# Split first tile between two PSUM banks, with reordered second-turn loads and a reordered Vector-engine tail

A Trainium2 kernel in raw Bass, reviewed for correctness before it was run.

## The reference

~~~python
import numpy as np
import jax
import jax.numpy as jnp
def _softmax(x, axis=-1):
    return jax.nn.softmax(x, axis=axis)
def _gelu(x):
    return jax.nn.gelu(x, approximate=True)
def _silu(x):
    return jax.nn.silu(x)
def _sigmoid(x):
    return jax.nn.sigmoid(x)
def _layernorm(x, axis=-1, eps=1e-05):
    m = jnp.mean(x, axis=axis, keepdims=True)
    v = jnp.var(x, axis=axis, keepdims=True)
    return (x - m) / jnp.sqrt(v + eps)
def _scatter_add(tgt, idx, src, axis=0):
    return tgt.at[idx].add(src)
def _segment_sum(src, seg, n):
    return jax.ops.segment_sum(src, seg, n)
kernel_name = 'mk_cond_resid_d2_seqx_r4_1a746b'
def setup_inputs(seed: int=0):
    np.random.seed(seed)
    _w = jnp.asarray
    def _rec_inputs():
        import jax
        import jax.numpy as jnp
        _rk = jax.random.key(seed)
        x = -7.109e-05 + 0.9999 * jax.random.normal(jax.random.fold_in(_rk, 1), (32, 64, 512), jnp.float32)
        _lenS = 64 - jax.random.randint(jax.random.fold_in(_rk, 7), (32,), 0, max(1, 64 // 4) + 1, jnp.int32)
        _lenS2 = 64 - jax.random.randint(jax.random.fold_in(_rk, 8), (32,), 0, max(1, 64 // 4) + 1, jnp.int32)
        itok_B_1_198 = jax.random.randint(jax.random.fold_in(_rk, 11), (32,), 1, 199, jnp.int32)
        itok_B_0_6 = jax.random.randint(jax.random.fold_in(_rk, 12), (32,), 0, 7, jnp.int32)
        return (x, itok_B_1_198, itok_B_0_6)
    x, itok_B_1_198, itok_B_0_6 = _rec_inputs()
    def _L0_cond_setup():
        import jax, jax.numpy as jnp
        import numpy as np
        B, C, T = (128, 64, 512)
        S, D = (200, 64)
        key = jax.random.key(seed)
        k1, k2, k3 = jax.random.split(key, 3)
        x = jax.random.normal(k1, (B, C, T), dtype=jnp.float32)
        conditions = jax.random.randint(k2, (B,), 0, S, dtype=jnp.int64)
        weights = jax.random.normal(k3, (S, C, D), dtype=jnp.float32) / jnp.sqrt(jnp.float32(C))
        return {'x': x, 'conditions': conditions, 'weights': weights}
    _L0_cond_all = _L0_cond_setup()
    _L0_cond_in = {k: v for k, v in _L0_cond_all.items() if k in ('weights',)}
    del _L0_cond_all
    def _L1_cond_setup():
        import jax, jax.numpy as jnp
        import numpy as np
        B, T, D_IN, D_OUT = (16, 512, 512, 512)
        N_ADAPTERS, RANK = (8, 16)
        key = jax.random.key(seed)
        k_x, k_w, k_a, k_b, k_s, k_idx = jax.random.split(key, 6)
        x = jax.random.normal(k_x, (B, T, D_IN), dtype=jnp.float32)
        W = jax.random.normal(k_w, (D_OUT, D_IN), dtype=jnp.float32) * (1.0 / np.sqrt(D_IN))
        A = jax.random.normal(k_a, (N_ADAPTERS, RANK, D_IN), dtype=jnp.float32) * 0.02
        Bm = jax.random.normal(k_b, (N_ADAPTERS, D_OUT, RANK), dtype=jnp.float32) * 0.02
        scalings = jnp.ones((N_ADAPTERS,), dtype=jnp.float32)
        adapter_idx = jax.random.randint(k_idx, (B,), 0, N_ADAPTERS, dtype=jnp.int32)
        return {'x': x, 'W': W, 'A': A, 'Bm': Bm, 'scalings': scalings, 'adapter_idx': adapter_idx}
    _L1_cond_all = _L1_cond_setup()
    _L1_cond_in = {k: v for k, v in _L1_cond_all.items() if k in ('W', 'A', 'Bm', 'scalings')}
    del _L1_cond_all
    return {'x': x, 'itok_B_1_198': itok_B_1_198, 'itok_B_0_6': itok_B_0_6, 'L0_cond_weights': _L0_cond_in['weights'], 'L1_cond_W': _L1_cond_in['W'], 'L1_cond_A': _L1_cond_in['A'], 'L1_cond_Bm': _L1_cond_in['Bm'], 'L1_cond_scalings': _L1_cond_in['scalings']}
def reference(x, itok_B_1_198, itok_B_0_6, L0_cond_weights, L1_cond_W, L1_cond_A, L1_cond_Bm, L1_cond_scalings):
    import jax
    import jax.numpy as jnp
    def _L0_cond_ref(x, conditions, weights):
        import jax, jax.numpy as jnp
        import numpy as np
        B, C, T = (128, 64, 512)
        S, D = (200, 64)
        w = weights[conditions]
        return jnp.einsum('bct,bcd->bdt', x, w)
    def _L1_cond_ref(x, W, A, Bm, scalings, adapter_idx):
        import jax, jax.numpy as jnp
        import numpy as np
        B, T, D_IN, D_OUT = (16, 512, 512, 512)
        N_ADAPTERS, RANK = (8, 16)
        H = jnp.einsum('btd,od->bto', x, W)
        A_b = A[adapter_idx]
        B_b = Bm[adapter_idx]
        s_b = scalings[adapter_idx]
        xa = jnp.einsum('btd,brd->btr', x, A_b)
        delta = jnp.einsum('btr,bor->bto', xa, B_b)
        delta = jax.lax.stop_gradient(delta * s_b[:, None, None])
        return H + delta
    x = x + _L0_cond_ref(x, itok_B_1_198, L0_cond_weights)
    x = x + _L1_cond_ref(x, L1_cond_W, L1_cond_A, L1_cond_Bm, L1_cond_scalings, itok_B_0_6)
    return x
_drawn_inputs = setup_inputs
def setup_inputs(seed=0):
    import zlib
    import numpy as np
    out = dict(_drawn_inputs(seed))
    spreads = {'L1_cond_scalings': (1.0, 0.2)}
    factors = {}
    for name, (base, spread) in spreads.items():
        noise = np.random.default_rng([zlib.crc32(name.encode()), seed]).standard_normal(out[name].shape)
        drawn = base * np.exp(spread * noise) if base else spread * noise
        out[name] = jnp.asarray(drawn.astype(out[name].dtype))
    for name, factor in factors.items():
        out[name] = (out[name] * factor).astype(out[name].dtype)
    return out
~~~

## The kernel before

This version passed the check below.

~~~python
from contextlib import ExitStack
import concourse.bass as bass
from concourse import mybir
def adapted_residual_kernel(nc, x, indices, w0, w_t, a_t, b_t, scalings, b_parts, out):
    fp32 = mybir.dt.float32
    fp32r = mybir.dt.float32r
    int32 = mybir.dt.int32
    ALU = mybir.AluOpType
    ACT = mybir.ActivationFunctionType
    ds = bass.ds
    SAMPLES, C, T = x.shape
    P = 128
    PER = P // C
    TILES = SAMPLES // PER
    PAIRS = TILES // 2
    K = T // P
    ADAPTERS, RANK, OUT = b_t.shape
    AC = PER * RANK
    ROW = AC + OUT + AC
    HALF = (OUT + AC) // 2
    GROUPS = 4
    BANK = 512
    TURN = 6
    WARM_UP = 18
    FIRST = (AC, 0)
    OUT0 = (HALF, HALF - AC)
    SKIP0 = (0, AC)
    LOW_RANK_AT = ((1, HALF - AC), (0, 0))
    ctx = ExitStack()
    with ctx:
        def sb(name, shape, dt):
            return ctx.enter_context(nc.sbuf_tensor(name, shape, dt))
        def ps(name, shape):
            return ctx.enter_context(nc.psum_tensor(name, shape, fp32))
        def sem(name):
            return ctx.enter_context(nc.semaphore(name))
        index_sb = sb("index_sb", [1, 2, SAMPLES], int32)
        x_sb = sb("x_sb", [P, 2, T], fp32)
        w0_sb = sb("w0_sb", [P, 2, P], fp32)
        ident = sb("ident", [P, P], fp32)
        w_raw = sb("w_raw", [P, K, OUT], fp32)
        moving = sb("moving", [P, 2, K, ROW], fp32r)
        a_raw = sb("a_raw", [P, ADAPTERS, K * RANK], fp32)
        a_table = sb("a_table", [P, ADAPTERS, 2, K * RANK], fp32r)
        scale_sb = sb("scale_sb", [P, 1], fp32)
        b_raw = sb("b_raw", [P, OUT], fp32)
        b_split = sb("b_split", [P, 2, OUT], fp32r)
        b_table = sb("b_table", [C, ADAPTERS, OUT], fp32)
        b_stack = sb("b_stack", [P, 2, OUT], fp32r)
        y_high = sb("y_high", [P, 2, K * P], fp32r)
        y_low = sb("y_low", [P, 2, K * P], fp32r)
        warm = sb("warm", [1, 2], fp32)
        mask = sb("mask", [P, AC], fp32)
        low_rank = sb("low_rank", [P, AC], fp32)
        low_rank_split = sb("low_rank_split", [P, P], fp32r)
        low_rank_t = sb("low_rank_t", [P, 2, P], fp32r)
        out_sb = sb("out_sb", [P, TILES, OUT], fp32)
        y_ps = [ps(f"y_ps{i}", [P, K * P]) for i in range(2)]
        acc_ps = [[ps(f"acc_ps{i}_{j}", [P, BANK]) for j in range(2)] for i in range(2)]
        turn_ps = ps("turn_ps", [P, P])
        warm_ps = ps("warm_ps", [P, P])
        index_loaded = sem("index_loaded")
        tile_loaded = [sem("even_tile_loaded"), sem("odd_tile_loaded")]
        w_loaded = [sem(f"w_loaded{i}") for i in range(2)]
        a_loaded = sem("a_loaded")
        b_loaded = sem("b_loaded")
        w0_cleared = sem("w0_cleared")
        ident_step = sem("ident_step")
        ident_ready = sem("ident_ready")
        warm_ready = sem("warm_ready")
        mask_ready = sem("mask_ready")
        split_cleared = sem("split_cleared")
        w_diag = sem("w_diag")
        w_high_ready = sem("w_high_ready")
        w_low_ready = sem("w_low_ready")
        a_high_ready = sem("a_high_ready")
        a_ready = sem("a_ready")
        b_high_ready = sem("b_high_ready")
        b_low_ready = sem("b_low_ready")
        b_part_stored = [sem("b_high_stored"), sem("b_low_stored")]
        b_table_loaded = [sem("b_table_loaded"), sem("b_table_twins_loaded")]
        w0_ready = sem("w0_ready")
        a_cols_ready = sem("a_cols_ready")
        b_stack_ready = sem("b_stack_ready")
        b_twins_ready = sem("b_twins_ready")
        last_bank0_done = sem("last_bank0_done")
        y_done = sem("y_done")
        y_high_ready = sem("y_high_ready")
        y_low_ready = sem("y_low_ready")
        main_done = sem("main_done")
        low_rank_done = sem("low_rank_done")
        masked = sem("masked")
        split_high = sem("split_high")
        split_ready = sem("split_ready")
        turned = sem("turned")
        low_rank_ready = sem("low_rank_ready")
        acc_done = sem("acc_done")
        out0_ready = sem("out0_ready")
        out1_ready = sem("out1_ready")
        stored = sem("stored")
        LOADED = 16 * (1 + PER)
        block = ctx.enter_context(nc.Block())
        def read_indices(eng, kind, t, count):
            _, values = nc.values_load_multi_w_load_instructions(
                index_sb[0:1, kind, ds(PER * t, PER)], engines=(eng.engine,), min_val=0, max_val=count - 1)
            return values
        @block.sync
        def _(sync):
            sync.dma_start(index_sb[:], indices.rearrange("(a i) n -> a i n", a=1)).then_inc(index_loaded, 16)
            def load_x(t, odd):
                sync.dma_start(x_sb[:, odd, :], x[ds(PER * t, PER), :, :].rearrange("s c l -> (s c) l"),
                               ).then_inc(tile_loaded[odd], 16)
            def w0_of(t):
                return read_indices(sync, 0, t, w0.shape[0])
            def load_w0(which, odd):
                for s in range(PER):
                    sync.dma_start(w0_sb[s * C:(s + 1) * C, odd, s * C:(s + 1) * C],
                                   w0[ds(which[s], 1), :, :].rearrange("a c d -> (a c) d"),
                                   ).then_inc(tile_loaded[odd], 16)
            load_x(0, 0)
            sync.wait_ge(index_loaded, 16)
            sync.wait_ge(w0_cleared, 1)
            load_w0(w0_of(0), 0)
            load_x(1, 1)
            load_w0(w0_of(1), 1)
            sync.dma_start(b_raw[:], b_t.rearrange("a r n -> (a r) n")).then_inc(b_loaded, 16)
            sync.dma_start(scale_sb[:], scalings.rearrange("(a n) -> a n", n=1).to_broadcast([ADAPTERS, RANK]),
                           ).then_inc(b_loaded, 16)
            second = [w0_of(2), w0_of(3)]
            for odd in range(2):
                sync.wait_ge(y_done, 1 + odd)
                load_w0(second[odd], odd)
                load_x(2 + odd, odd)
            for twins in range(2):
                for part in range(2):
                    sync.wait_ge(b_part_stored[part], 16)
                    g = 2 * twins + part
                    sync.dma_start(b_table[g * RANK:(g + 1) * RANK, :, :], b_parts[part].rearrange("a r n -> r a n"),
                                   ).then_inc(b_table_loaded[twins], 16)
            with sync.Fori(2, PAIRS) as n:
                for odd in range(2):
                    sync.wait_ge(y_done, 2 * n + odd - 1)
                    load_x(2 * n + odd, odd)
                    load_w0(w0_of(2 * n + odd), odd)
            last, odd = TILES - 1, 1
            sync.wait_ge(out1_ready, TILES)
            sync.dma_start(out[PER * last:, :, OUT0[odd]:].rearrange("s c l -> (s c) l"),
                           out_sb[:, last, OUT0[odd]:]).then_inc(stored, 16)
        @block.gpsimd
        def _(pool):
            nc.gpsimd.memset(ident[:], 0.0).then_inc(ident_step, 1)
            nc.gpsimd.memset(w0_sb[:], 0.0).then_inc(w0_cleared, 1)
            pool.wait_ge(ident_step, 1)
            nc.gpsimd.affine_select(out=ident[:], in_=ident[:], compare_op=ALU.not_equal, fill=1.0,
                                    base=0, pattern=[[-1, P]], channel_multiplier=1).then_inc(ident_ready, 1)
            pool.wait_ge(ident_ready, 1)
            def add_identity(turn, odd):
                pool.wait_ge(tile_loaded[odd], LOADED * (turn + 1))
                nc.gpsimd.tensor_tensor(out=w0_sb[:, odd, :], in0=w0_sb[:, odd, :], in1=ident[:],
                                        op=ALU.add).then_inc(w0_ready, 1)
            def adapters_of(t):
                return read_indices(pool, 1, t, ADAPTERS)
            def take_a(which, t, odd, first=False):
                at = 0 if odd else AC + OUT
                if not first:
                    pool.wait_ge(main_done, t - 1)
                for s in range(PER):
                    dst = moving[:, :, :, at + s * RANK:at + (s + 1) * RANK].rearrange("p h k r -> p (h k) r")
                    src = a_table[:, ds(which[s], 1), :, :].rearrange("p a h (k r) -> p (a h k) r", k=K)
                    nc.gpsimd.tensor_copy(dst, src.bitcast(fp32)).then_inc(a_cols_ready, 1)
            pool.wait_ge(index_loaded, 16)
            first = [adapters_of(0), adapters_of(1)]
            add_identity(0, 0)
            pool.wait_ge(a_ready, 1)
            take_a(first[0], 0, 0, first=True)
            add_identity(0, 1)
            take_a(first[1], 1, 1, first=True)
            with pool.Fori(1, PAIRS) as n:
                add_identity(n, 0)
                take_a(adapters_of(2 * n), 2 * n, 0)
                add_identity(n, 1)
                take_a(adapters_of(2 * n + 1), 2 * n + 1, 1)
        @block.scalar
        def _(act):
            def load_w(j):
                act.dma_start(w_raw[:, 2 * j:2 * j + 2, :],
                              w_t[2 * j * P:2 * (j + 1) * P, :].rearrange("(k p) n -> p k n", p=P),
                              ).then_inc(w_loaded[j], 16)
            load_w(0)
            act.dma_start(a_raw[:], a_t).then_inc(a_loaded, 16)
            load_w(1)
            act.wait_ge(warm_ready, 1)
            nc.scalar.activation(warm[0:1, 1:2], warm[0:1, 0:1], ACT.Copy)
            def high_of_y(t, odd):
                act.wait_ge(y_done, t + 1)
                nc.scalar.activation(y_high[:, odd, :], y_ps[odd][:], ACT.Copy).then_inc(y_high_ready, 1)
            def copy_bank0(t, odd):
                act.wait_ge(acc_done, t + 1)
                nc.scalar.activation(
                    out_sb[:, ds(t, 1), 0:OUT0[odd]].rearrange("p a n -> p (a n)"),
                    acc_ps[odd][0][:, SKIP0[odd]:SKIP0[odd] + OUT0[odd]], ACT.Copy).then_inc(out0_ready, 1)
            def store(t):
                act.wait_ge(out1_ready, t + 1)
                act.wait_ge(out0_ready, t + 1)
                act.dma_start(out[ds(PER * t, PER), :, :].rearrange("(a s) c l -> (s c) a l", a=1),
                              out_sb[:, ds(t, 1), :]).then_inc(stored, 16)
            for k in range(K):
                act.wait_ge(w_diag, k + 1)
                nc.scalar.activation(moving[:, 0, k, AC:AC + OUT], w_raw[:, k, :], ACT.Copy).then_inc(w_high_ready, 1)
            high_of_y(0, 0)
            def store_b(part):
                act.dma_start(b_parts[part].rearrange("a r n -> (a r) n"),
                              b_split[:, part, :].bitcast(fp32)).then_inc(b_part_stored[part], 16)
            act.wait_ge(b_loaded, 16 * 2)
            nc.scalar.activation(b_split[:, 0, :], b_raw[:], ACT.Copy, scale=scale_sb[:, 0:1]).then_inc(b_high_ready, 1)
            act.wait_ge(b_high_ready, 1)
            store_b(0)
            act.wait_ge(b_low_ready, 1)
            store_b(1)
            high_of_y(1, 1)
            first = [read_indices(act, 1, t, ADAPTERS) for t in range(2)]
            high_of_y(2, 0)
            act.wait_ge(b_table_loaded[0], 16 * 2)
            for t in range(2):
                for s in range(PER):
                    nc.scalar.activation(b_stack[s * C + C // 2:(s + 1) * C, t, :],
                                         b_table[0:C // 2, ds(first[t][s], 1), :].rearrange("p a n -> p (a n)"),
                                         ACT.Copy).then_inc(b_twins_ready, 1)
            copy_bank0(0, 0)
            high_of_y(3, 1)
            copy_bank0(1, 1)
            with act.Fori(1, PAIRS - 1) as n:
                high_of_y(2 * n + 2, 0)
                store(2 * n - 2)
                copy_bank0(2 * n, 0)
                high_of_y(2 * n + 3, 1)
                store(2 * n - 1)
                copy_bank0(2 * n + 1, 1)
            store(TILES - 4)
            store(TILES - 3)
            copy_bank0(TILES - 2, 0)
            store(TILES - 2)
            last, odd = TILES - 1, 1
            act.wait_ge(last_bank0_done, 1)
            nc.scalar.activation(out_sb[:, last, 0:OUT0[odd]],
                                 acc_ps[odd][0][:, SKIP0[odd]:SKIP0[odd] + OUT0[odd]],
                                 ACT.Copy).then_inc(out0_ready, 1)
            act.wait_ge(out0_ready, TILES)
            act.dma_start(out[PER * last:, :, 0:OUT0[odd]].rearrange("s c l -> (s c) l"),
                          out_sb[:, last, 0:OUT0[odd]]).then_inc(stored, 16)
            act.wait_ge(stored, 16 * (TILES + 1))
        @block.vector
        def _(dve):
            nc.vector.memset(warm[:], 0.0).then_inc(warm_ready, 1)
            nc.vector.memset(mask[:], 0.0).then_inc(mask_ready, 1)
            nc.vector.memset(low_rank_split[:].bitcast(fp32), 0.0).then_inc(split_cleared, 1)
            dve.wait_ge(mask_ready, 1)
            for s in range(PER):
                nc.vector.memset(mask[s * C:(s + 1) * C, s * RANK:(s + 1) * RANK], 1.0).then_inc(mask_ready, 1)
            def low_of_y(t, odd):
                dve.wait_ge(y_high_ready, t + 1)
                nc.vector.tensor_tensor(out=y_low[:, odd, :], in0=y_ps[odd][:],
                                        in1=y_high[:, odd, :].bitcast(fp32),
                                        op=ALU.subtract).then_inc(y_low_ready, 1)
            def low_rank_part(t, odd):
                bank, at = LOW_RANK_AT[odd]
                dve.wait_ge(low_rank_done, t + 1)
                nc.vector.tensor_tensor(out=low_rank[:], in0=acc_ps[odd][bank][:, at:at + AC], in1=mask[:],
                                        op=ALU.mult).then_inc(masked, 1)
                parts = low_rank_split[:].rearrange("p (s h b r) -> p h s b r", s=PER, b=2, h=2)
                whole = low_rank[:].rearrange("p (s b r) -> p s b r", s=PER, b=1).to_broadcast([P, PER, 2, RANK])
                dve.wait_ge(masked, t + 1)
                nc.vector.tensor_copy(parts[:, 0], whole).then_inc(split_high, 1)
                dve.wait_ge(split_high, t + 1)
                nc.vector.tensor_tensor(out=parts[:, 1], in0=whole, in1=parts[:, 0].bitcast(fp32),
                                        op=ALU.subtract).then_inc(split_ready, 1)
            def take_turned(t, odd):
                dve.wait_ge(turned, t + 1)
                nc.vector.tensor_copy(low_rank_t[:, odd, :], turn_ps[:]).then_inc(low_rank_ready, 1)
            def copy_bank1(t, odd):
                dve.wait_ge(acc_done, t + 1)
                nc.vector.tensor_copy(out_sb[:, ds(t, 1), OUT0[odd]:OUT].rearrange("p a n -> p (a n)"),
                                      acc_ps[odd][1][:, 0:OUT - OUT0[odd]]).then_inc(out1_ready, 1)
            def adapters_of(t):
                return read_indices(dve, 1, t, ADAPTERS)
            def take_b(which, odd, rows=C):
                for s in range(PER):
                    nc.vector.tensor_copy(b_stack[s * C:s * C + rows, odd, :],
                                          b_table[0:rows, ds(which[s], 1), :].rearrange("p a n -> p (a n)"),
                                          ).then_inc(b_stack_ready, 1)
            def low_of_w(k):
                dve.wait_ge(w_high_ready, k + 1)
                nc.vector.tensor_tensor(out=moving[:, 1, k, AC:AC + OUT], in0=w_raw[:, k, :],
                                        in1=moving[:, 0, k, AC:AC + OUT].bitcast(fp32),
                                        op=ALU.subtract).then_inc(w_low_ready, 1)
            def add_diagonal(j):
                dve.wait_ge(w_loaded[j], 16)
                for k in (2 * j, 2 * j + 1):
                    diag = w_raw[:, k, k * P:(k + 1) * P]
                    nc.vector.tensor_tensor(out=diag, in0=diag, in1=ident[:], op=ALU.add).then_inc(w_diag, 1)
            dve.wait_ge(ident_ready, 1)
            dve.wait_ge(index_loaded, 16)
            first = [adapters_of(0), adapters_of(1)]
            add_diagonal(0)
            low_of_w(0)
            dve.wait_ge(a_loaded, 16)
            nc.vector.tensor_copy(a_table[:, :, 0, :], a_raw[:]).then_inc(a_high_ready, 1)
            dve.wait_ge(a_high_ready, 1)
            nc.vector.tensor_tensor(out=a_table[:, :, 1, :], in0=a_raw[:],
                                    in1=a_table[:, :, 0, :].bitcast(fp32),
                                    op=ALU.subtract).then_inc(a_ready, 1)
            add_diagonal(1)
            for k in range(1, K):
                low_of_w(k)
            low_of_y(0, 0)
            dve.wait_ge(b_high_ready, 1)
            nc.vector.scalar_tensor_tensor(out=b_split[:, 1, :], in0=b_raw[:], scalar=scale_sb[:, 0:1],
                                           in1=b_split[:, 0, :].bitcast(fp32),
                                           op0=ALU.mult, op1=ALU.subtract).then_inc(b_low_ready, 1)
            dve.wait_ge(mask_ready, 1 + PER)
            dve.wait_ge(split_cleared, 1)
            low_rank_part(0, 0)
            low_of_y(1, 1)
            first.append(adapters_of(2))
            take_turned(0, 0)
            low_of_y(2, 0)
            low_rank_part(1, 1)
            dve.wait_ge(b_table_loaded[0], 16 * 2)
            take_b(first[0], 0, C // 2)
            take_b(first[1], 1, C // 2)
            take_turned(1, 1)
            copy_bank1(0, 0)
            dve.wait_ge(b_table_loaded[1], 16 * 2)
            take_b(first[2], 0)
            first.append(adapters_of(3))
            low_of_y(3, 1)
            copy_bank1(1, 1)
            take_b(first[3], 1)
            def tile(t, odd):
                low_rank_part(t, odd)
                take_turned(t, odd)
                which = adapters_of(t + 2)
                copy_bank1(t, odd)
                low_of_y(t + 2, odd)
                take_b(which, odd)
            with dve.Fori(1, PAIRS - 1) as n:
                tile(2 * n, 0)
                tile(2 * n + 1, 1)
            for t in (TILES - 2, TILES - 1):
                low_rank_part(t, t % 2)
                take_turned(t, t % 2)
                copy_bank1(t, t % 2)
        @block.tensor
        def _(pe):
            def layer0(t, odd):
                pe.wait_ge(w0_ready, t + 1)
                for k in range(K):
                    last = nc.tensor.matmul(y_ps[odd][:, k * P:(k + 1) * P],
                                            x_sb[:, odd, k * P:(k + 1) * P], w0_sb[:, odd, :],
                                            start=True, stop=True)
                last.then_inc(y_done, 1)
            def main_bank(t, odd, bank, started, before_last_pass=None):
                at = FIRST[odd] + bank * HALF
                for n, (y, part) in enumerate(((y_high, 0), (y_high, 1), (y_low, 0))):
                    if not started and n == 1:
                        pe.wait_ge(w_low_ready, K)
                    if n == 2:
                        pe.wait_ge(y_low_ready, t + 1)
                        if before_last_pass:
                            before_last_pass()
                    for k in range(K):
                        ins = nc.tensor.matmul(acc_ps[odd][bank][:, 0:HALF], y[:, odd, k * P:(k + 1) * P],
                                               moving[:, part, k, at:at + HALF],
                                               start=(n == 0 and k == 0), stop=(n == 2 and k == K - 1))
                return ins
            def delta(t, odd, last=False):
                pe.wait_ge(low_rank_ready, t + 1)
                pe.wait_ge(b_stack_ready, PER * (t + 1))
                bank0 = nc.tensor.matmul(acc_ps[odd][0][:, SKIP0[odd]:SKIP0[odd] + OUT0[odd]],
                                         low_rank_t[:, odd, :], b_stack[:, odd, 0:OUT0[odd]],
                                         start=False, stop=True, skip_group_check=True)
                if last:
                    bank0.then_inc(last_bank0_done, 1)
                nc.tensor.matmul(acc_ps[odd][1][:, 0:OUT - OUT0[odd]], low_rank_t[:, odd, :],
                                 b_stack[:, odd, OUT0[odd]:OUT], start=False, stop=True,
                                 skip_group_check=True).then_inc(acc_done, 1)
            def layer1(t, odd, started=True, between=None, before_last_pass=None):
                pe.wait_ge(y_high_ready, t + 1)
                pe.wait_ge(a_cols_ready, PER * (t + 1))
                if started:
                    pe.wait_ge(out0_ready, t - 1)
                    pe.wait_ge(out1_ready, t - 1)
                else:
                    pe.wait_ge(w_high_ready, K)
                with_a = LOW_RANK_AT[odd][0]
                main_bank(t, odd, with_a, started).then_inc(low_rank_done, 1)
                if between:
                    between()
                main_bank(t, odd, 1 - with_a, True, before_last_pass).then_inc(main_done, 1)
            def turn(t):
                pe.wait_ge(split_ready, t + 1)
                nc.tensor.transpose(turn_ps[:], low_rank_split[:].bitcast(fp32), ident[:]).then_inc(turned, 1)
            def tile(t, odd):
                layer1(t, odd)
                turn(t)
                layer0(t + 2, odd)
                delta(t, odd)
            pe.wait_ge(ident_ready, 1)
            for _ in range(WARM_UP):
                nc.tensor.matmul(warm_ps[:], ident[:], ident[:], start=True, stop=True)
            layer0(0, 0)
            layer1(0, 0, started=False, between=lambda: layer0(1, 1))
            turn(0)
            layer0(2, 0)
            layer1(1, 1, started=False)
            turn(1)
            pe.wait_ge(b_twins_ready, PER)
            delta(0, 0)
            layer0(3, 1)
            pe.wait_ge(b_twins_ready, PER * 2)
            delta(1, 1)
            with pe.Fori(2, TILES - 2, TURN) as first:
                for j in range(TURN):
                    tile(first + j, j % 2)
            last = TILES - 1
            layer1(last - 1, 0)
            turn(last - 1)
            layer1(last, 1, between=lambda: delta(last - 1, 0), before_last_pass=lambda: turn(last))
            delta(last, 1, last=True)
def kernel(x, itok_B_1_198, itok_B_0_6, L0_cond_weights, L1_cond_W, L1_cond_A, L1_cond_Bm, L1_cond_scalings):
    import numpy as np
    import concourse.bacc as bacc
    from concourse import mybir as mb
    from concourse.bass_utils import run_bass_kernel_spmd
    n_adapters, rank, d_in = L1_cond_A.shape
    P = 128
    K = d_in // P
    arrays = {
        "x": np.asarray(x),
        "indices": np.stack([np.asarray(itok_B_1_198), np.asarray(itok_B_0_6)]),
        "w0": np.asarray(L0_cond_weights),
        "w_t": np.asarray(L1_cond_W).T,
        "a_t": np.asarray(L1_cond_A).reshape(n_adapters, rank, K, P).transpose(3, 0, 2, 1).reshape(P, n_adapters, K * rank),
        "b_t": np.asarray(L1_cond_Bm).transpose(0, 2, 1),
        "scalings": np.asarray(L1_cond_scalings),
    }
    arrays = {name: np.ascontiguousarray(a) for name, a in arrays.items()}
    nc = bacc.Bacc("TRN2", target_bir_lowering=False, num_devices=1)
    args = [nc.dram_tensor(name, a.shape, mb.dt.from_np(a.dtype), kind="ExternalInput").ap()
            for name, a in arrays.items()]
    args.append(nc.dram_tensor("b_parts", (2,) + arrays["b_t"].shape, mb.dt.float32, kind="Internal").ap())
    args.append(nc.dram_tensor("out", arrays["x"].shape, mb.dt.float32, kind="ExternalOutput").ap())
    adapted_residual_kernel(nc, *args)
    result = run_bass_kernel_spmd(nc, [arrays], core_ids=[0])
    return result.results[0]["out"]
~~~

## The change

The change shortens the start and the end of the pipeline. Layer 0 of tile 0 puts its first two column blocks in `start_ps`, which replaces the warm-up bank, so that ScalarE and VectorE can split that half into high and low parts while TensorE still fills the other half in `y_ps[0]`. Layer 1 of tile 0 then starts on the first half and waits for the second only at `k == K // 2`. At the end VectorE takes the low-rank part of the last tile before it copies bank 1 of the tile before it, and the second-turn x loads go ahead of their w0 loads.

~~~diff
--- before.py
+++ after.py
@@ -57,9 +57,9 @@
         out_sb = sb("out_sb", [P, TILES, OUT], fp32)
         y_ps = [ps(f"y_ps{i}", [P, K * P]) for i in range(2)]
         acc_ps = [[ps(f"acc_ps{i}_{j}", [P, BANK]) for j in range(2)] for i in range(2)]
         turn_ps = ps("turn_ps", [P, P])
-        warm_ps = ps("warm_ps", [P, P])
+        start_ps = ps("start_ps", [P, K // 2 * P])
         index_loaded = sem("index_loaded")
         tile_loaded = [sem("even_tile_loaded"), sem("odd_tile_loaded")]
         w_loaded = [sem(f"w_loaded{i}") for i in range(2)]
         a_loaded = sem("a_loaded")
@@ -84,9 +84,12 @@
         b_stack_ready = sem("b_stack_ready")
         b_twins_ready = sem("b_twins_ready")
         last_bank0_done = sem("last_bank0_done")
         y_done = sem("y_done")
+        y_half_done = sem("y_half_done")
         y_high_ready = sem("y_high_ready")
+        y_half_high_ready = sem("y_half_high_ready")
+        y_half_low_ready = sem("y_half_low_ready")
         y_low_ready = sem("y_low_ready")
         main_done = sem("main_done")
         low_rank_done = sem("low_rank_done")
         masked = sem("masked")
@@ -128,10 +131,10 @@
                            ).then_inc(b_loaded, 16)
             second = [w0_of(2), w0_of(3)]
             for odd in range(2):
                 sync.wait_ge(y_done, 1 + odd)
+                load_x(2 + odd, odd)
                 load_w0(second[odd], odd)
-                load_x(2 + odd, odd)
             for twins in range(2):
                 for part in range(2):
                     sync.wait_ge(b_part_stored[part], 16)
                     g = 2 * twins + part
@@ -206,9 +209,14 @@
                               out_sb[:, ds(t, 1), :]).then_inc(stored, 16)
             for k in range(K):
                 act.wait_ge(w_diag, k + 1)
                 nc.scalar.activation(moving[:, 0, k, AC:AC + OUT], w_raw[:, k, :], ACT.Copy).then_inc(w_high_ready, 1)
-            high_of_y(0, 0)
+            act.wait_ge(y_half_done, 1)
+            nc.scalar.activation(y_high[:, 0, 0:K // 2 * P], start_ps[:],
+                                 ACT.Copy).then_inc(y_half_high_ready, 1)
+            act.wait_ge(y_done, 1)
+            nc.scalar.activation(y_high[:, 0, K // 2 * P:], y_ps[0][:, K // 2 * P:],
+                                 ACT.Copy).then_inc(y_high_ready, 1)
             def store_b(part):
                 act.dma_start(b_parts[part].rearrange("a r n -> (a r) n"),
                               b_split[:, part, :].bitcast(fp32)).then_inc(b_part_stored[part], 16)
             act.wait_ge(b_loaded, 16 * 2)
@@ -311,9 +319,16 @@
                                     op=ALU.subtract).then_inc(a_ready, 1)
             add_diagonal(1)
             for k in range(1, K):
                 low_of_w(k)
-            low_of_y(0, 0)
+            dve.wait_ge(y_half_high_ready, 1)
+            nc.vector.tensor_tensor(out=y_low[:, 0, 0:K // 2 * P], in0=start_ps[:],
+                                    in1=y_high[:, 0, 0:K // 2 * P].bitcast(fp32),
+                                    op=ALU.subtract).then_inc(y_half_low_ready, 1)
+            dve.wait_ge(y_high_ready, 1)
+            nc.vector.tensor_tensor(out=y_low[:, 0, K // 2 * P:], in0=y_ps[0][:, K // 2 * P:],
+                                    in1=y_high[:, 0, K // 2 * P:].bitcast(fp32),
+                                    op=ALU.subtract).then_inc(y_low_ready, 1)
             dve.wait_ge(b_high_ready, 1)
             nc.vector.scalar_tensor_tensor(out=b_split[:, 1, :], in0=b_raw[:], scalar=scale_sb[:, 0:1],
                                            in1=b_split[:, 0, :].bitcast(fp32),
                                            op0=ALU.mult, op1=ALU.subtract).then_inc(b_low_ready, 1)
@@ -345,31 +360,40 @@
                 take_b(which, odd)
             with dve.Fori(1, PAIRS - 1) as n:
                 tile(2 * n, 0)
                 tile(2 * n + 1, 1)
-            for t in (TILES - 2, TILES - 1):
-                low_rank_part(t, t % 2)
-                take_turned(t, t % 2)
-                copy_bank1(t, t % 2)
+            low_rank_part(TILES - 2, 0)
+            take_turned(TILES - 2, 0)
+            low_rank_part(TILES - 1, 1)
+            copy_bank1(TILES - 2, 0)
+            take_turned(TILES - 1, 1)
+            copy_bank1(TILES - 1, 1)
         @block.tensor
         def _(pe):
-            def layer0(t, odd):
+            def layer0(t, odd, halves=False):
                 pe.wait_ge(w0_ready, t + 1)
                 for k in range(K):
-                    last = nc.tensor.matmul(y_ps[odd][:, k * P:(k + 1) * P],
+                    y_bank = start_ps if halves and k < K // 2 else y_ps[odd]
+                    last = nc.tensor.matmul(y_bank[:, k * P:(k + 1) * P],
                                             x_sb[:, odd, k * P:(k + 1) * P], w0_sb[:, odd, :],
                                             start=True, stop=True)
+                    if halves and k == K // 2 - 1:
+                        last.then_inc(y_half_done, 1)
                 last.then_inc(y_done, 1)
             def main_bank(t, odd, bank, started, before_last_pass=None):
                 at = FIRST[odd] + bank * HALF
                 for n, (y, part) in enumerate(((y_high, 0), (y_high, 1), (y_low, 0))):
                     if not started and n == 1:
                         pe.wait_ge(w_low_ready, K)
                     if n == 2:
+                        if not started and t == 0:
+                            pe.wait_ge(y_half_low_ready, 1)
                         pe.wait_ge(y_low_ready, t + 1)
                         if before_last_pass:
                             before_last_pass()
                     for k in range(K):
+                        if not started and t == 0 and n == 0 and k == K // 2:
+                            pe.wait_ge(y_high_ready, 1)
                         ins = nc.tensor.matmul(acc_ps[odd][bank][:, 0:HALF], y[:, odd, k * P:(k + 1) * P],
                                                moving[:, part, k, at:at + HALF],
                                                start=(n == 0 and k == 0), stop=(n == 2 and k == K - 1))
                 return ins
@@ -384,9 +408,12 @@
                 nc.tensor.matmul(acc_ps[odd][1][:, 0:OUT - OUT0[odd]], low_rank_t[:, odd, :],
                                  b_stack[:, odd, OUT0[odd]:OUT], start=False, stop=True,
                                  skip_group_check=True).then_inc(acc_done, 1)
             def layer1(t, odd, started=True, between=None, before_last_pass=None):
-                pe.wait_ge(y_high_ready, t + 1)
+                if not started and t == 0:
+                    pe.wait_ge(y_half_high_ready, 1)
+                else:
+                    pe.wait_ge(y_high_ready, t + 1)
                 pe.wait_ge(a_cols_ready, PER * (t + 1))
                 if started:
                     pe.wait_ge(out0_ready, t - 1)
                     pe.wait_ge(out1_ready, t - 1)
@@ -406,10 +433,10 @@
                 layer0(t + 2, odd)
                 delta(t, odd)
             pe.wait_ge(ident_ready, 1)
             for _ in range(WARM_UP):
-                nc.tensor.matmul(warm_ps[:], ident[:], ident[:], start=True, stop=True)
-            layer0(0, 0)
+                nc.tensor.matmul(start_ps[:, 0:P], ident[:], ident[:], start=True, stop=True)
+            layer0(0, 0, halves=True)
             layer1(0, 0, started=False, between=lambda: layer0(1, 1))
             turn(0)
             layer0(2, 0)
             layer1(1, 1, started=False)
~~~

## The check

The check is the build for the chip, then a run in the instruction-level simulator with its race detector on. The run must end, and the outputs must be finite and agree with the reference within bounds. The ways it can end:

A. it passes
B. a data race: two accesses to the same memory (SBUF, PSUM or DRAM) that nothing orders, a PSUM bank conflict among them
C. a semaphore race: a wait that different increments can meet, or an increment or clear that is not ordered with a wait and can change what the wait sees
D. deadlock or hang: instructions wait on each other for ever, whether the build finds the cycle, the simulator stops, or the run times out
E. NaN or inf turns up in an output or on the way
F. wrong values: finite, but they differ from the reference by more than the check allows
G. a read of memory that was never written or still holds another tile's data, or an access out of bounds
H. the build refuses the kernel: no space, an operand or instruction that the hardware rules do not allow, or a check of the builder such as low-precision accumulation
I. the chip stops the program with an error

## The review, before the run

Sizes: PER=2, TILES=16, PAIRS=8, K=4, AC=32, HALF=272, so `K // 2 * P` is 256.

**PSUM space and `start_ps`.** Six full banks hold `y_ps` and `acc_ps`. `turn_ps` takes 512 bytes and `start_ps` takes 1 KiB. Packed together they end 1.5 KiB into the seventh bank; padded, they use banks seven and eight. Neither layout straddles a bank.

The Trainium skill's PSUM page says that two engines in one bank and quadrant collide even on disjoint columns. The possible shared bank with `turn_ps` therefore needs checking. ScalarE and VectorE read `start_ps` only for tile 0, and TensorE passes `pe.wait_ge(y_half_low_ready, 1)` before `turn(0)`, the first write of `turn_ps`. That closes it.

**Tile 0, first half.** The warm-up matmuls and blocks k=0,1 write `start_ps` in TensorE order. Block k=1 increments `y_half_done`, ScalarE waits for 1 and reads, and VectorE waits for `y_half_high_ready`. Meanwhile k=2,3 write `y_ps[0]`, a different bank.

**Tile 0, second half.** ScalarE waits for `y_done` 1 and reads only `y_ps[0][:, K // 2 * P:]`, and VectorE follows on `y_high_ready`. While ScalarE reads `y_ps[0]`, VectorE may read `start_ps`, again a different bank. The unwritten columns 0:256 of `y_ps[0]` are not read until `layer0(2, 0)` has written all four blocks.

**Layer 1 of tile 0.** Pass 0 reads `y_high` blocks 0,1 after `y_half_high_ready` and blocks 2,3 after the new `y_high_ready` wait at k=2. Pass 2 waits for both low semaphores. The second `main_bank` has `started=True` and reads data already waited for. `layer0(2, 0)` overwrites `y_ps[0]` after the `y_low_ready` wait, which follows both readers.

**Counts.** `y_done`, `y_high_ready` and `y_low_ready` still rise by one per tile, so the later `t + 1` waits hold. The three new semaphores each have one increment of 1. In the `Fori` body `not started` is false, so `t == 0` is never evaluated on a loop value. `layer1(1, 1, started=False)` takes the normal branch and waits for 2.

**Second-turn loads.** After `y_done` reaches `1 + odd`, both `x_sb[:, odd]` and `w0_sb[:, odd]` are free. Each turn still adds 48 to `tile_loaded[odd]`. Pool waits for 96, and turn 2 cannot issue before `y_done` 3, so only these increments can meet that wait.

**VectorE tail.** This deserves the least trust, since one `low_rank`, one `low_rank_split` and one `turn_ps` serve both tiles.
- `take_turned(14)` waits for `turned` 15, so the transpose has read `low_rank_split`, and `split_ready` 15 preceded it. `low_rank_part(15)` may overwrite both SBUF buffers.
- `turn(15)` overwrites `turn_ps` only after `delta(14)` waited for `low_rank_ready` 15, which marks its read done.
- `low_rank_part(15)` needs `low_rank_done` 16. The first bank of `layer1(15)` needs `out0_ready` and `out1_ready` at 14, not tile 14's copies, so there is no cycle.
- `copy_bank1(14)` needs `acc_done` 15 from `delta(14)`, whose `low_rank_ready` 15 and `b_stack_ready` 30 are already produced. `turn(15)` needs `split_ready` 16, and then `take_turned(15)` and `delta(15)` follow.
- Banks: VectorE reads `acc_ps[1][0]` while TensorE writes `acc_ps[0]` or `acc_ps[1][1]`. The copy of `acc_ps[0][1]` starts after `delta(14)`, and TensorE never writes that bank again.

**Start-up cycle.** ScalarE finishes the W highs before it waits for `y_half_done`. VectorE finishes the W lows and the A table before it waits for `y_half_high_ready`. `layer0(0)` needs only `w0_ready`, which depends on neither. No cycle exists.

**Shapes and numerics.** Every new ScalarE and VectorE operand is [128, 256], with `y_high` and `y_low` still fp32r. The subtraction takes one PSUM and one SBUF input. Products and accumulation order are unchanged.

Chances: A 94%, B 2%, C 1%, D 1%, E 0.3%, F 0.5%, G 0.4%, H 0.7%, I 0.1%.

Forecast: A

## The result

The version passed the check.

## An earlier try

An earlier version of this change failed with a data race:

~~~text
PsumBankConflict: PSUM bank conflict (core 0): Activation READ(y_ps0) and the earlier PE WRITE(y_ps0) both use PSUM bank 0, partitions 0-31, and nothing orders them: the earlier instruction is PE instruction #22 and engine Activation is only synchronized with PE instructions through #20. Two engines may not access one 2048-byte PSUM bank within the same 32-partition quadrant at the same time, reads included and whether or not their bytes overlap (here partitions 0-127 on PE and 0-127 on Activation): the bank is one single-ported RAM per partition and the hardware does not arbitrate. On trn2 the NEFF runs to completion and NRT reports TRAINIUM_NC_ERROR_TYPE_PSUM_COLLISION (NRT_EXEC_COMPLETED_WITH_ERR, code 1004), a colliding read can return corrupted data and a colliding Activation or DVE write is mostly dropped; measured for every pairing of a PE write, an Activation read or write and a DVE read or write in one block, clean across quadrants and across banks. Order the two with a semaphore wait, or put them on different banks. (neuron-cc's scheduler fences such pairs, in a pass concourse does not run; Tile serializes the accesses to each PSUM bank.)
[cut]
~~~

From that version to this one:

~~~diff
--- before.py
+++ after.py
@@ -58,7 +58,7 @@
         y_ps = [ps(f"y_ps{i}", [P, K * P]) for i in range(2)]
         acc_ps = [[ps(f"acc_ps{i}_{j}", [P, BANK]) for j in range(2)] for i in range(2)]
         turn_ps = ps("turn_ps", [P, P])
-        warm_ps = ps("warm_ps", [P, P])
+        start_ps = ps("start_ps", [P, K // 2 * P])
         index_loaded = sem("index_loaded")
         tile_loaded = [sem("even_tile_loaded"), sem("odd_tile_loaded")]
         w_loaded = [sem(f"w_loaded{i}") for i in range(2)]
@@ -88,6 +88,7 @@
         y_half_done = sem("y_half_done")
         y_high_ready = sem("y_high_ready")
         y_half_high_ready = sem("y_half_high_ready")
+        y_half_low_ready = sem("y_half_low_ready")
         y_low_ready = sem("y_low_ready")
         main_done = sem("main_done")
         low_rank_done = sem("low_rank_done")
@@ -210,7 +211,7 @@
                 act.wait_ge(w_diag, k + 1)
                 nc.scalar.activation(moving[:, 0, k, AC:AC + OUT], w_raw[:, k, :], ACT.Copy).then_inc(w_high_ready, 1)
             act.wait_ge(y_half_done, 1)
-            nc.scalar.activation(y_high[:, 0, 0:K // 2 * P], y_ps[0][:, 0:K // 2 * P],
+            nc.scalar.activation(y_high[:, 0, 0:K // 2 * P], start_ps[:],
                                  ACT.Copy).then_inc(y_half_high_ready, 1)
             act.wait_ge(y_done, 1)
             nc.scalar.activation(y_high[:, 0, K // 2 * P:], y_ps[0][:, K // 2 * P:],
@@ -319,7 +320,14 @@
             add_diagonal(1)
             for k in range(1, K):
                 low_of_w(k)
-            low_of_y(0, 0)
+            dve.wait_ge(y_half_high_ready, 1)
+            nc.vector.tensor_tensor(out=y_low[:, 0, 0:K // 2 * P], in0=start_ps[:],
+                                    in1=y_high[:, 0, 0:K // 2 * P].bitcast(fp32),
+                                    op=ALU.subtract).then_inc(y_half_low_ready, 1)
+            dve.wait_ge(y_high_ready, 1)
+            nc.vector.tensor_tensor(out=y_low[:, 0, K // 2 * P:], in0=y_ps[0][:, K // 2 * P:],
+                                    in1=y_high[:, 0, K // 2 * P:].bitcast(fp32),
+                                    op=ALU.subtract).then_inc(y_low_ready, 1)
             dve.wait_ge(b_high_ready, 1)
             nc.vector.scalar_tensor_tensor(out=b_split[:, 1, :], in0=b_raw[:], scalar=scale_sb[:, 0:1],
                                            in1=b_split[:, 0, :].bitcast(fp32),
@@ -364,7 +372,8 @@
             def layer0(t, odd, halves=False):
                 pe.wait_ge(w0_ready, t + 1)
                 for k in range(K):
-                    last = nc.tensor.matmul(y_ps[odd][:, k * P:(k + 1) * P],
+                    y_bank = start_ps if halves and k < K // 2 else y_ps[odd]
+                    last = nc.tensor.matmul(y_bank[:, k * P:(k + 1) * P],
                                             x_sb[:, odd, k * P:(k + 1) * P], w0_sb[:, odd, :],
                                             start=True, stop=True)
                     if halves and k == K // 2 - 1:
@@ -376,6 +385,8 @@
                     if not started and n == 1:
                         pe.wait_ge(w_low_ready, K)
                     if n == 2:
+                        if not started and t == 0:
+                            pe.wait_ge(y_half_low_ready, 1)
                         pe.wait_ge(y_low_ready, t + 1)
                         if before_last_pass:
                             before_last_pass()
@@ -423,7 +434,7 @@
                 delta(t, odd)
             pe.wait_ge(ident_ready, 1)
             for _ in range(WARM_UP):
-                nc.tensor.matmul(warm_ps[:], ident[:], ident[:], start=True, stop=True)
+                nc.tensor.matmul(start_ps[:, 0:P], ident[:], ident[:], start=True, stop=True)
             layer0(0, 0, halves=True)
             layer1(0, 0, started=False, between=lambda: layer0(1, 1))
             turn(0)
~~~

## Which parts matter

Each of these was run through the same check:

- the change without its part at lines 210 to 315 (from `high_of_y(0, 0)`) of the kernel before: read memory that it had not written, or went out of bounds ("RuntimeError: Attempt to read data for psum tensor y_ps0 (id: 1) accessed memory that's partially uninitialized")

## Why

The version passed. The riskiest place is the first half of tile 0, where ScalarE now reads layer 0's result while TensorE is still producing the rest.

**Separate banks.** TensorE increments `y_half_done` after block k=1 and goes straight on to blocks 2 and 3. The semaphore covers only the blocks before it, so the later writes must land in another bank. That is done by `y_bank = start_ps if halves and k < K // 2 else y_ps[odd]`. `y_ps` is 512 fp32 wide, a whole 2048-byte bank, so `start_ps` cannot lie in it.

The earlier try decides this point. It had ScalarE read `y_ps[0][:, 0:K // 2 * P]` after the same `y_half_done` wait. It failed with "Activation READ(y_ps0) and the earlier PE WRITE(y_ps0) both use PSUM bank 0", although the columns were disjoint. The Trainium skill's PSUM page states the same rule: two engines collide per bank and quadrant, whatever the addresses.

**Readers follow the writer.** Columns 0:256 of `y_ps[0]` are no longer written for tile 0. Both readers therefore had to change: each takes the first half from `start_ps` and the second from `y_ps[0][:, K // 2 * P:]`. The run without the part from `high_of_y(0, 0)` shows the cost of missing this: it stopped on a read of `y_ps0` that was "partially uninitialized". By the code, that reader is the ScalarE activation over all of `y_ps[0]`, because `low_of_y` waits for `y_high_ready` first. That variant also lacked the increments of `y_half_high_ready`, for which TensorE waits, but the read failed before any hang was reported.

**Layer 1 of tile 0.** Pass 0 starts after `pe.wait_ge(y_half_high_ready, 1)` and meets `pe.wait_ge(y_high_ready, 1)` at `k == K // 2`. Without the second wait, blocks 2 and 3 of `y_high` could be read before ScalarE wrote them (not run). Pass 2 waits for `y_half_low_ready` and `y_low_ready`.

**Reuse of the banks.** `layer0(2, 0)` writes `y_ps[0]` after TensorE's `y_low_ready` wait. VectorE's subtraction behind that increment had itself waited for ScalarE's `y_high_ready`. If the allocator puts `turn_ps` in the bank of `start_ps`, `turn(0)` still comes after `pe.wait_ge(y_half_low_ready, 1)`. The allocation is not shown.

**VectorE tail.** `low_rank_part(TILES - 1, 1)` rewrites `low_rank_split` after `take_turned(TILES - 2, 0)` has waited for the transpose that read it. `turn(last)` rewrites `turn_ps` after `delta(last - 1, 0)` has waited for `low_rank_ready`. The moved `copy_bank1(TILES - 2, 0)` stands before `take_turned(TILES - 1, 1)`, which `delta(last, 1)` needs, but it closes no cycle: the `delta(last - 1, 0)` that it waits for needs nothing later in VectorE's order, and `layer1(last, 1)` waits only for 14 on `out0_ready` and `out1_ready`.

A small slip here would hang. With `copy_bank1(TILES - 2, 0)` placed before `take_turned(TILES - 2, 0)`, VectorE would wait at the copy for `acc_done`. That increment belongs to TensorE's `delta(last - 1, 0)`, which waits for the `low_rank_ready` increment of the later `take_turned` (not run).

**Loads.** Swapping `load_x` and `load_w0` keeps 48 increments per turn, and both sit behind the same `y_done` wait.

**Not settled.** No run isolates the load order, the tail order, the wait at `k == K // 2`, or the separate `y_half_low_ready` wait. The last may be redundant for the data, because the later `y_low_ready` comes from the same in-order engine.

## On a chip

No run on a chip is shown, so whether the split start and the reordered tail save time is open. For the bank clash the tool message reports chip measurements: the program runs to completion with code 1004 and a colliding read can return corrupted data. The orderings traced here rest on semaphores, program order within an engine and separate banks in the code, not on timing.

## The review in hindsight

The forecast was right. The step that decided it is "Meanwhile k=2,3 write `y_ps[0]`, a different bank." This is exactly the property that the earlier try lacked. The review checked the bank rather than the columns, and it carried the same rule over to the possible sharing of a bank by `start_ps` and `turn_ps`.

It also closed the second hazard with "The unwritten columns 0:256 of `y_ps[0]` are not read until `layer0(2, 0)` has written all four blocks." The run with the readers left unchanged failed on that very tensor, so this check carried real weight.

It gave least trust to the VectorE tail. The reasoning there holds against the code. The two failures shown, however, both lie in the start of tile 0, so that start was the more delicate place. The start-up paragraph follows only `layer0(0)`. It does not trace `layer0(1, 1)`, whose `w0_ready` depends, through Pool's program order, on `a_ready` from VectorE. VectorE produces `a_ready` before its new waits, so the conclusion stands.

## What to carry to other kernels

When a consumer is let in halfway through a producer's run of PSUM writes, check the bank and not only the columns: a semaphore at the halfway point does not order the writes that follow it. If half of a result moves to another tensor, change every reader that took the whole, or it reads columns that were not written for that result. After reordering one engine's tail, recheck each shared buffer and each wait across engines against the new program order.
